# A change to a kernel

A Trainium2 kernel in raw Bass. Each change is traced through the code before it is run; then its result is given, and at the end why.

## The inputs

From the reference program:

~~~python
kernel_name = 'mk_decoder_postln_d1_seqx_r4_e5bc86'
~~~

The reference program's inputs, by name, type and shape:

~~~text
x: float32 [4, 512, 512]
ctx_1024: float32 [4, 512, 256]
L0_attn_wq: float32 [512, 2048]
L0_attn_wk: float32 [512, 2048]
L0_attn_wv: float32 [512, 2048]
L0_attn_conv_q_w: float32 [2048, 4]
L0_attn_conv_k_w: float32 [2048, 4]
L0_attn_conv_v_w: float32 [2048, 4]
L0_attn_A_log: float32 [16]
L0_attn_dt_bias: float32 [2048]
L0_attn_proxy_w: float32 [128, 128]
L0_attn_unc_w: float32 [512, 64]
L0_attn_head_embed: float32 [16, 4]
L0_attn_mlp_w1: float32 [8, 32]
L0_attn_mlp_b1: float32 [32]
L0_attn_mlp_w2: float32 [32, 32]
L0_attn_mlp_b2: float32 [32]
L0_attn_bb_w: float32 [32]
L0_attn_bb_b: float32 [1]
L0_attn_bd_w: float32 [32]
L0_attn_bd_b: float32 [1]
L0_attn_lam_w: float32 [32]
L0_attn_lam_b: float32 [1]
L0_attn_ab_w: float32 [32]
L0_attn_ab_b: float32 [1]
L0_attn_ad_w: float32 [32]
L0_attn_ad_b: float32 [1]
L0_attn_g1_w: float32 [512, 128]
L0_attn_g2_w: float32 [128, 2048]
L0_attn_g2_b: float32 [2048]
L0_attn_onorm_w: float32 [128]
L0_attn_wo: float32 [2048, 512]
L0_xattn_in_proj_w: float32 [512, 256]
L0_xattn_conv_w: float32 [512, 4]
L0_xattn_conv_b: float32 [512]
L0_xattn_x_proj_w: float32 [48, 512]
L0_xattn_dt_proj_w: float32 [512, 16]
L0_xattn_dt_proj_b: float32 [512]
L0_xattn_A_log: float32 [512, 16]
L0_xattn_D: float32 [512]
L0_ffn_Wg: float32 [1408, 512]
L0_ffn_Wu: float32 [1408, 512]
L0_ffn_Wd: float32 [512, 1408]
L0_ffn_Wr: float32 [8, 512]
L0_ffn_Ag: float32 [8, 16, 512]
L0_ffn_Bg: float32 [8, 1408, 16]
L0_ffn_Au: float32 [8, 16, 512]
L0_ffn_Bu: float32 [8, 1408, 16]
L0_ffn_Ad: float32 [8, 16, 1408]
L0_ffn_Bd: float32 [8, 512, 16]
~~~

## The kernel

This version passes the check below. Parts that the changes do not touch are left out, as marked.

~~~python
import math
from contextlib import ExitStack
import concourse.bass as bass
from concourse import mybir
F32 = mybir.dt.float32
I32 = mybir.dt.int32
ALU = mybir.AluOpType
ACT = mybir.ActivationFunctionType
AX_X = mybir.AxisListType.X
P = 128
B, T, D = 4, 512, 512
DC = D // P
TT = T // P
H = 16
BINS = 64
HID = 32
EPS = 1e-6
NORM_EPS = 1e-5
LEVELS = 7
HALF = P // 2
DI, DS, DR, CTX = 512, 16, 16, 256
ET = DI // P
DFF, E, R = 1408, 8, 16
FC = DFF // P
LORA_SCALE = 2.0
Q_SCALE = float(P) ** -0.5
LN_BINS_INV = 1.0 / math.log(BINS)
def spread(ap, shape):
    return ap.broadcast_to(shape)
def ssm_stage(nc, io):
    NB = 4
    with ExitStack() as ctx:
        def sb(name, shape):
            return ctx.enter_context(nc.sbuf_tensor("m_" + name, shape, F32))
        def ps(name, shape=(P, 512)):
            return ctx.enter_context(nc.psum_tensor("m_" + name, list(shape), F32))
        def sem(name):
            return ctx.enter_context(nc.semaphore("m_" + name))
        ident = sb("ident", [P, P])
# ... lines 40 to 42 left out
        cols = sb("cols", [P, ET, 4 + 1 + 1 + 1 + DS])
# ... lines 44 to 50 left out
        b_rows = sb("b_rows", [P, DS, T])
# ... lines 52 to 86 left out
        passed = sem("passed")
        with nc.Block() as block:
            @block.sync
            def _(sp):
# ... lines 91 to 107 left out
            def _(pe):
# ... lines 109 to 147 left out
            def _(act):
# ... lines 149 to 153 left out
                with act.Fori(0, B) as b:
# ... lines 155 to 158 left out
                    for et in range(ET):
# ... lines 160 to 162 left out
                        nc.scalar.activation(tap[:, et % 2], p_x[:, et % 2], ACT.Copy,
                                                          scale=cols[:, et, 3:4]).then_inc(tapped, 1)
# ... lines 165 to 183 left out
                    for et in range(ET):
                        act.wait_ge(delta_ready, b * ET + et + 1)
                        for n in range(DS):
# ... lines 187 to 189 left out
                            nc.scalar.activation(da[:, i % NB], delta[:, et], ACT.Exp,
                                                                scale=neg_a[:, et, n:n + 1]).then_inc(da_ready, 1)
                    act.drain().then_inc(rounds, 1)
            @block.vector
            def _(dve):
                dve.wait_ge(weights, 80)
                with dve.Fori(0, B) as b:
                    dve.wait_ge(rounds, 4 * b + 1)
                    for et in range(ET):
                        dve.wait_ge(tapped, b * ET + et + 1)
                        for s in range(1, 4):
                            last = nc.vector.scalar_tensor_tensor(
# ... lines 202 to 239 left out
            def _(pool):
# ... lines 241 to 257 left out
P_NORM, P_BETA_SLOW, P_BETA_FAST, P_LAMBDA, P_AMP_SLOW, P_AMP_FAST = range(6)
# ... lines 259 to 271 left out
def attn_stage(nc, io):
    with ExitStack() as ctx:
        def sb(name, shape, dt=F32):
            return ctx.enter_context(nc.sbuf_tensor("a_" + name, shape, dt))
        def sem(name):
            return ctx.enter_context(nc.semaphore("a_" + name))
        pb = ctx.enter_context(nc.psum_tensor("a_pb", [P, 8, 512], F32))
        ident = sb("ident", [P, P])
        ones = sb("ones", [P, HID])
        mean_w = sb("mean_w", [P, HID])
        eps_col = sb("eps_col", [P, 1])
# ... lines 283 to 295 left out
        with ExitStack() as once:
# ... lines 297 to 304 left out
            cols = sb1("cols", [P, 12, B * TT])
# ... lines 306 to 309 left out
            shifted = sem1("shifted")
# ... lines 311 to 319 left out
            with nc.Block() as block:
                @block.sync
                def _(sp):
# ... lines 323 to 333 left out
                def _(pool):
# ... lines 335 to 340 left out
                def _(pe):
# ... lines 342 to 360 left out
                def _(act):
# ... lines 362 to 379 left out
                def _(dve):
# ... lines 381 to 403 left out
                    nc.vector.tensor_reduce(cols[:, 1], ez, AX_X, ALU.add).then_inc(summed, 1)
# ... lines 405 to 415 left out
                    rows = work[:, 6].rearrange("p (t b m) -> p t b m", t=TT, b=B)
                    for tt in range(TT):
                        last = nc.vector.tensor_scalar(rows[:, tt], spread(ent[:, tt], [P, B, HID]),
                                                       LN_BINS_INV, None, ALU.mult)
                    last.then_inc(ent_rows, 1)
# ... lines 421 to 515 left out
        gate_ready = sem("gate_ready")
# ... lines 517 to 521 left out
        passed = sem("passed")
# ... lines 523 to 529 left out
        with nc.Block() as block:
            @block.sync
            def _(sp):
                sp.sem_inc(o_stored, 1)
                sp.dma_start(w_qkv[:], io["w_qkv"][0]).then_inc(w_in, 16)
                sp.sem_inc(rounds, 1)
# ... lines 536 to 546 left out
            def _(pe):
# ... lines 548 to 560 left out
                with pe.Fori(0, H) as h:
# ... lines 562 to 583 left out
                    for bn, bp, bi, lv, bs, step in slots():
                        if bn is not None and step < 6:
# ... lines 586 to 592 left out
                            w, rows = (sel[q, :], rnorm[q, :]) if step == P_NORM else (w_out[q, step - 1], hf[q, :])
                            nc.tensor.matmul(pb[:, piece_bank(bn, step)], w, rows, start=True, stop=True).then_inc(piece_sum, 1)
# ... lines 595 to 614 left out
                        if bi is not None:
# ... lines 616 to 619 left out
                            pe.sem_inc(passed, 1)
# ... lines 621 to 678 left out
                        if bi is not None and lv:
                            hs = 1 << lv
                            pe.wait_ge(w_ready, h * IW * B + IW * bi + lv)
                            pe.sem_inc(passed, 1)
# ... lines 683 to 726 left out
                    for b in range(B):
                        if b:
                            pe.wait_ge(gate_ready, h * B + b)
# ... lines 730 to 734 left out
            def _(act):
                def tap(g, t):
# ... lines 737 to 740 left out
                    nc.scalar.activation(work[:, CONV + t % 2], pb[:, PROJ[t]], ACT.Copy,
                                         scale=taps[:, 4 * i + 3:4 * i + 4]).then_inc(tapped, 1)
                def silu(g, t):
                    b, i = ORDER[t]
                    act.wait_ge(convolved, g * TILES + t + 1)
                    nc.scalar.activation((ks[:, b, 0], bv[:, b, 0], nq[:, b, 0, QUERY])[i], work[:, CONV + t % 2],
                                         ACT.Silu).then_inc(silued, 1)
# ... lines 748 to 754 left out
                with act.Fori(0, H) as h:
# ... lines 756 to 768 left out
                    for n, dst in enumerate((EN, VN, VHN, KN)):
                        last = nc.scalar.activation(work[:, dst], pb[:, 2 + n], ACT.Sqrt)
                    last.then_inc(rooted, 1)
# ... lines 772 to 779 left out
                    nc.scalar.activation(hf[:], pb[:, 1], ACT.Silu, bias=small[:, 5:6]).then_inc(hf_ready, 1)
# ... lines 781 to 783 left out
                    act.sem_inc(passed, 1)
                    for bn, bp, bi, lv, bs, step in slots():
                        if bn is not None and 1 <= step <= 5:
# ... lines 787 to 795 left out
                            dst = gates[:, step - 1] if step <= P_LAMBDA else e1[:, bn % 2, step - P_AMP_SLOW]
                            nc.scalar.activation(dst, pb[:, piece_bank(bn, step)], ACT.Sigmoid,
                                                                  bias=b_out[:, step - 1:step]).then_inc(piece_used, 1)
                        if bn is not None and step == 6:
                            act.drain()
                            nc.scalar.activation(e1[:, bn % 2], e1[:, bn % 2], ACT.Exp,
                                                                scale=cur[:, C_DECAY:C_DECAY + 1]).then_inc(e1_ready, 1)
# ... lines 803 to 837 left out
                    act.sem_inc(passed, 1)
# ... lines 839 to 843 left out
                    nc.scalar.activation(work[:, 4], pb[:, BANK_N], ACT.Sqrt, bias=eps_col[:]).then_inc(o_root, 1)
                    for b in range(B):
                        act.wait_ge(gate_sum, h * B + b + 1)
                        nc.scalar.activation(work[:, 6 + b], pb[:, GATE_BANKS[b]], ACT.Sigmoid,
                                             bias=cur[:, C_G2B:C_G2B + 1]).then_inc(gate_ready, 1)
# ... lines 849 to 854 left out
            def _(dve):
                nc.vector.memset(w_sb[:], 0.0)
                dve.drain().then_inc(cleared, 1)
                def convolve(g, t):
# ... lines 859 to 861 left out
                    for s in range(1, 4):
                        last = nc.vector.scalar_tensor_tensor(
# ... lines 864 to 867 left out
                    last.then_inc(convolved, 1)
# ... lines 869 to 873 left out
                with dve.Fori(0, H) as h:
                    dve.wait_ge(rounds, 5 * h + 5)
                    nc.vector.tensor_copy(cur[:].unsqueeze(1), head_cols[:, bass.ds(h, 1), :]).then_inc(cur_ready, 1)
                    dve.drain()
                    for b in range(B):
# ... lines 879 to 883 left out
                        nc.vector.tensor_tensor(work[:, V_VH + b % 2], bv[:, b, 0], pb[:, b % 2], ALU.mult).then_inc(err_ready, 1)
# ... lines 885 to 902 left out
                    nc.vector.scalar_tensor_tensor(
                        work[:, FEAT], work[:, L1P], small[:, 3:4], work[:, FEAT], ALU.mult, ALU.add).then_inc(feat_ready, 1)
# ... lines 905 to 908 left out
                    nc.vector.tensor_copy(taps[:].unsqueeze(1), head_cols[:, bass.ds(h + 1, 1), 0:12]).then_inc(taps_ready, 1)
                    for bn, bp, bi, lv, bs, step in slots():
                        if bn is not None:
                            if step == P_NORM:
                                dve.wait_ge(piece_sum, h * 6 * B + 6 * bn + 1)
                                nc.vector.tensor_tensor(ks[:, bn, 0], ks[:, bn, 0],
                                                                         pb[:, BANK_N], ALU.mult).then_inc(piece_used, 1)
# ... lines 916 to 923 left out
                            if step == 5:
                                for rate in (SLOW, FAST):
                                    last = nc.vector.scalar_tensor_tensor(
                                        nq[:, bn, rate, NEG_K], ks[:, bn, 0], -1.0, gates[:, P_BETA_SLOW - 1 + rate],
                                        ALU.mult, ALU.mult)
                                last.then_inc(nq_ready, 1)
                        if bp is not None:
                            dve.drain()
                            dve.wait_ge(product, h * PS * B + PS * bp + step + 1)
                            if step == 0:
# ... lines 934 to 937 left out
                                nc.vector.tensor_tensor(
                                    apt[:, bp % 3, :, QUERY], products.rearrange("p r (c t) -> p (r c) t", c=TT),
                                    spread(ident[:].unsqueeze(1), [P, PAIRS, P]), ALU.mult).then_inc(kept, 1)
                                dve.wait_ge(e1_ready, h * B + bp + 1)
                                for rate in (SLOW, FAST):
                                    last = nc.vector.tensor_tensor(
                                        nq[:, bp, rate], nq[:, bp, rate],
                                        spread(e1[:, bp % 2, rate:rate + 1], [P, 2, T]), ALU.mult)
                                last.then_inc(nq_decayed, 1)
                            else:
# ... lines 948 to 951 left out
                                dve.sem_inc(passed, 1)
# ... lines 953 to 955 left out
                                for rate in (SLOW, FAST):
                                    part = right(nq[:, bp, rate], hs)
                                    last = nc.vector.tensor_tensor(
# ... lines 959 to 961 left out
                                nc.vector.tensor_tensor(tot_of(bp, level + 1), pairs[:, :, 0],
                                                                         pairs[:, :, 1], ALU.mult).then_inc(nq_decayed, 1)
# ... lines 964 to 967 left out
                                dve.sem_inc(passed, 1)
                                nc.vector.copy_predicated(right(apt[:, bp % 3, :, NEG_K], hs), level_mask,
                                                          compact(level_products[:, :, NEG_K], hs)).then_inc(kept, 1)
                        if bs is not None and step % 2 == 1 and step < PS - 1:
                            c = step // 2
                            dve.wait_ge(s_sum, h * TT * B + TT * bs + c + 1)
                            for rate in (SLOW, FAST):
                                part = pb[:, BANK_S, rate * P:(rate + 1) * P]
                                if c == 0:
                                    last = nc.vector.tensor_copy(state[:, rate], part)
                                else:
                                    i = rate * TT + c
                                    last = nc.vector.scalar_tensor_tensor(
                                        state[:, rate], state[:, rate], tot_chunk[:, bs, i:i + 1], part,
                                        ALU.mult, ALU.add)
                            last.then_inc(state_ready, 1)
                        if bi is not None and lv == 0:
                            dve.wait_ge(xy_ready, h * B + bi + 1)
                            dve.wait_ge(w_sum, h * IS * B + IS * bi + 1)
                            dve.sem_inc(passed, 1)
# ... lines 988 to 994 left out
                        if bi is not None and lv:
                            hs = 1 << lv
                            dve.wait_ge(xy_sum, h * IW * B + IW * bi + lv)
                            dve.sem_inc(passed, 1)
# ... lines 999 to 1013 left out
                    for b in range(B):
# ... lines 1015 to 1018 left out
                        dve.wait_ge(gate_ready, h * B + b + 1)
                        nc.vector.tensor_tensor(o_t[:, b], o_t[:, b], work[:, 6 + b], ALU.mult).then_inc(o_ready, 1)
                    dve.drain().then_inc(rounds, 1)
            @block.gpsimd
            def _(pool):
                pool.sem_inc(rounds, 1)
                with pool.Fori(0, H) as h:
                    pool.wait_ge(rounds, 5 * h + 5)
                    pool.wait_ge(hf_ready, h + 1)
                    for bn, bp, bi, lv, bs, step in slots():
                        if bn is not None and step == 0:
                            pool.wait_ge(piece_used, h * 6 * B + 6 * bn + 1)
                            pool.sem_inc(passed, 1)
                            nc.gpsimd.tensor_copy(ks[:, bn, 1], ks[:, bn, 0]).then_inc(k_copied, 1)
                        if bp is not None and step == 0:
                            if bp >= 3:
                                pool.wait_ge(w_sum, h * IS * B + IS * (bp - 2))
                                pool.sem_inc(passed, 1)
# ... lines 1037 to 1041 left out
                            pool.sem_inc(passed, 1)
# ... lines 1043 to 1045 left out
                        if bp is not None and step >= 1:
# ... lines 1047 to 1054 left out
                            nc.gpsimd.tensor_tensor(part, part, spread(blocks, [P, T // hs, hs]),
                                                                     ALU.mult).then_inc(ks_decayed, 1)
                        if bn is not None and step == 4:
# ... lines 1058 to 1060 left out
                            nc.gpsimd.tensor_tensor(bv[:, bn, SLOW], bv[:, bn, SLOW],
                                                                   gates[:, P_BETA_SLOW - 1], ALU.mult).then_inc(bv_ready, 1)
                    pool.drain().then_inc(rounds, 1)
def norm_deviation(act, stats, eps_col, var_ready, dev_ready, due):
    act.wait_ge(var_ready, due)
    act.activation(stats[:, :, 6:7], stats[:, :, 7:8], ACT.Sqrt, bias=eps_col[:]).then_inc(dev_ready, 1)
def norm_rows(dve, sums, stats, out, var_ready, dev_ready, due):
# ... lines 1068 to 1078 left out
    for i in range(sums.shape[1]):
        last = dve.tensor_scalar(out[:, i], sums[:, i], stats[:, i, 8:9], stats[:, i, 6:7],
                                 ALU.subtract, ALU.mult)
    return last
def block_stage(nc, io):
    with ExitStack() as ctx:
        def sb(name, shape, dt=F32):
            return ctx.enter_context(nc.sbuf_tensor("b_" + name, shape, dt))
        def sem(name):
            return ctx.enter_context(nc.semaphore("b_" + name))
        pb = ctx.enter_context(nc.psum_tensor("b_pb", [P, 8, 512], F32))
        GROUPS, GH = 4, H // 4
        NORMS = 2
        ident = sb("ident", [P, P])
        eps_col = sb("eps_col", [P, 1])
# ... lines 1094 to 1100 left out
        x2 = sb("x2", [P, TT, D])
        x2_t = sb("x2_t", [P, DC, T])
# ... lines 1103 to 1110 left out
        eps_ready = sem("eps_ready")
# ... lines 1112 to 1117 left out
        turned = sem("turned")
# ... lines 1119 to 1123 left out
        with nc.Block() as block:
            @block.sync
            def _(sp):
                sp.dma_start(ident[:], io["ident"]).then_inc(weights, 16)
                sp.dma_start(w_o[:], io["w_o"]).then_inc(weights, 16)
                for s in (*o_used, x_used, y_used, x2_t_ready, x2_stored, x2_t_stored):
                    sp.sem_inc(s, 1)
# ... lines 1131 to 1142 left out
            def _(pe):
                pe.wait_ge(weights, 32)
                def project(b, groups):
                    for g in groups:
                        pe.wait_ge(o_in[g], 16 * (b + 1))
                        for k in range(GH):
                            for tt in range(TT):
                                first, last = g + k == 0, g * GH + k == H - 1
# ... lines 1151 to 1153 left out
                def turn_gated(b):
# ... lines 1155 to 1160 left out
                    mm.then_inc(turned, 1)
# ... lines 1162 to 1180 left out
            def _(act):
                act.wait_ge(eps_ready, 1)
                with act.Fori(0, B) as b:
                    norm_deviation(act, stats, eps_col, var_ready, dev_ready, NORMS * b + 1)
                    act.wait_ge(x1_ready, b + 1)
                    nc.scalar.activation(gated[:], x1[:], ACT.Silu).then_inc(silu_ready, 1)
                    norm_deviation(act, stats, eps_col, var_ready, dev_ready, NORMS * b + 2)
                    act.wait_ge(x2_ready, b + 1)
                    act.dma_start(io["x2_rows"][b], x2[:]).then_inc(x2_stored, 16)
                    act.wait_ge(x2_turned, b + 1)
                    act.wait_ge(x2_t_stored, 16 * b + 1)
                    nc.scalar.copy(x2_t[:], pb[:, 4:4 + DC]).then_inc(x2_t_ready, 1)
                    act.wait_ge(x2_t_ready, b + 2)
                    act.dma_start(io["x2_t"][b], x2_t[:]).then_inc(x2_t_stored, 16)
            @block.vector
            def _(dve):
                nc.vector.memset(eps_col[:], NORM_EPS).then_inc(eps_ready, 1)
                with dve.Fori(0, B) as b:
                    dve.wait_ge(x_loaded, 16 * (b + 1))
                    dve.wait_ge(attn_sum, b + 1)
                    nc.vector.tensor_tensor(sums[:], x_in[:], pb[:, 0:TT], ALU.add).then_inc(x_used, 1)
                    norm_rows(dve, sums, stats, x1, var_ready, dev_ready, NORMS * b + 1).then_inc(x1_ready, 1)
                    dve.wait_ge(silu_ready, b + 1)
                    dve.wait_ge(y_loaded, 16 * (b + 1))
                    nc.vector.tensor_tensor(gated[:], y_in[:], gated[:], ALU.mult)
                    dve.drain().then_inc(y_used, 1)
                    dve.drain().then_inc(gated_ready, 1)
                    dve.wait_ge(x2_stored, 16 * b + 1)
                    dve.wait_ge(turned, b + 1)
# ... lines 1210 to 1216 stand in the diff
            return ctx.enter_context(nc.sbuf_tensor("f_" + name, shape, dt))
        def sem(name):
            return ctx.enter_context(nc.semaphore("f_" + name))
# ... lines 1220 to 1261 stand in the diff
        lora_weights = sem("lora_weights")
# ... lines 1263 to 1276 stand in the diff
        gate_ready = sem("gate_ready")
        h_ready = sem("h_ready")
        down_sum = sem("down_sum")
        down_ready = sem("down_ready")
        out_sum = sem("out_sum")
        var_ready = sem("var_ready")
        dev_ready = sem("dev_ready")
# ... lines 1284 to 1299 stand in the diff
                    sp.dma_start(w_gu[:, :, :, cols], io["w_gu"][:, :, :, cols]).then_inc(loaded, 16)
# ... lines 1301 to 1414 stand in the diff
                    dve.drain()
                    nc.vector.tensor_tensor(probs[:, 0], s, spread(probs[:, 2, :, 0:1], [P, TT, E]),
                                                          ALU.subtract).then_inc(shifted, 1)
                    dve.wait_ge(exped, b + 1)
                    nc.vector.tensor_reduce(probs[:, 3, :, 0], probs[:, 1], AX_X, ALU.add)
                    dve.drain()
                    nc.vector.reciprocal(probs[:, 4, :, 0], probs[:, 3, :, 0])
                    dve.drain()
                    nc.vector.tensor_tensor(probs[:, 5], probs[:, 1], spread(probs[:, 4, :, 0:1], [P, TT, E]), ALU.mult)
                    dve.drain()
                    other = spread(probs[:, 5].unsqueeze(2), [P, TT, E, E])
                    own = spread(probs[:, 5].unsqueeze(3), [P, TT, E, E])
                    more = compare[:, 0].rearrange("p t (a c) -> p t a c", a=E)
                    same = compare[:, 1].rearrange("p t (a c) -> p t a c", a=E)
                    nc.vector.tensor_tensor(more, other, own, ALU.is_gt)
                    nc.vector.tensor_tensor(same, other, own, ALU.is_equal)
                    dve.drain()
                    nc.vector.tensor_tensor(compare[:, 1], compare[:, 1],
                                            spread(before[:].rearrange("p a c -> p (a c)").unsqueeze(1), [P, TT, E * E]),
                                            ALU.mult)
                    dve.drain()
                    nc.vector.tensor_tensor(more, more, same, ALU.add)
# ... lines 1437 to 1465 stand in the diff
    def pack(x):
        return np.ascontiguousarray(x)
    def rows(x, n):
        return pack(x.reshape(n, P, -1).transpose(1, 0, 2))
    ident = np.eye(P, dtype=np.float32)
    out = {"ident": ident}
    out["ctx_t"] = pack(a["ctx_1024"].transpose(0, 2, 1).reshape(B, 2, P, T).transpose(0, 2, 1, 3))
    out["ssm_in_w"] = rows(a["xattn_in_proj_w"].T, 2)
    out["ssm_x_w"] = rows(a["xattn_x_proj_w"].T, ET)
    out["ssm_dt_w"] = pack(a["xattn_dt_proj_w"].T)
    out["ssm_cols"] = rows(np.concatenate([
        a["xattn_conv_w"], a["xattn_conv_b"][:, None], a["xattn_dt_proj_b"][:, None], a["xattn_D"][:, None],
        a["xattn_A_log"]], axis=1), ET)
    out["x_t"] = rows(a["x"].reshape(B * T, D).T, DC)
    out["g1"] = rows(a["attn_g1_w"], DC)
    out["unc"] = rows(a["attn_unc_w"], DC)
    out["proxy"] = pack(a["attn_proxy_w"])
    out["mlp_w2"] = pack(a["attn_mlp_w2"])
    out["w1_embed"] = pack(np.tile(a["attn_mlp_w1"][4:8], (1, B)))
    out["embed_t"] = pack(a["attn_head_embed"].T)
    out["small"] = pack(np.concatenate([
        np.tile(a["attn_mlp_w1"][0:4].T, (B, 1)),
        np.tile(np.stack([a["attn_mlp_b1"], a["attn_mlp_b2"]], 1), (B, 1)),
        np.tile(np.stack([a["attn_" + n + "_w"] for n in ("bb", "bd", "lam", "ab", "ad")], 1), (B, 1)),
        np.tile(np.stack([a["attn_" + n + "_b"] for n in ("bb", "bd", "lam", "ab", "ad")], 1), (P, 1)),
        a["attn_onorm_w"][:, None],
        np.tile(a["attn_A_log"][None, :], (P, 1)),
        a["attn_dt_bias"].reshape(H, P).T], axis=1))
    taps = [a["attn_conv_" + n + "_w"].reshape(H, P, 4) for n in "kvq"]
    out["head_cols"] = pack(np.concatenate(taps + [a["attn_g2_b"].reshape(H, P, 1)], axis=2).transpose(1, 0, 2))
    heads = np.stack([a["attn_w" + n].reshape(DC, P, H, P).transpose(2, 1, 0, 3) for n in "kvq"], axis=2)
    out["w_qkv"] = pack(np.concatenate([heads, np.zeros_like(heads[:1])]))
    out["g2"] = pack(a["attn_g2_w"].reshape(P, H, P).transpose(1, 0, 2))
    token = np.arange(P)[:, None]
    upper, lower = [], []
    for level in range(LEVELS):
        h = 1 << level
        block = (np.arange(HALF) // h)[None, :]
        upper.append((token // h == 2 * block).astype(np.int32))
        lower.append((token // h == 2 * block + 1).astype(np.int32))
    out["mask_u"] = pack(np.stack(upper, 1))
    out["mask_l"] = pack(np.stack(lower, 1))
    sel = np.zeros((P, P), np.float32)
    sel[::32] = 1.0
    out["sel"] = sel
    out["x_rows"] = pack(a["x"].reshape(B, TT, P, D).transpose(0, 2, 1, 3))
    out["w_o"] = rows(a["attn_wo"], H)
# ... lines 1513 to 1537 stand in the diff
    import numpy as np
    import concourse.bacc as _bacc
    from concourse.bass_utils import run_bass_kernel_spmd as _run
    nc = _bacc.Bacc("TRN2", target_bir_lowering=False, num_devices=1)
    arrays = layouts(inputs, np)
    io = {n: nc.dram_tensor("in_" + n, a.shape, mybir.dt.from_np(a.dtype), kind="ExternalInput").ap()
          for n, a in arrays.items()}
    for name, shape in (("y_ssm", (B, ET, P, T)), ("attn_o", (H, P, B * T)), ("x2_rows", (B, P, TT, D)),
                        ("x2_t", (B, P, DC, T))):
        io[name] = nc.dram_tensor(name, shape, F32, kind="Internal").ap()
    io["out"] = nc.dram_tensor("out_0_dram", (B, P, TT, D), F32, kind="ExternalOutput").ap()
    ssm_stage(nc, io)
    attn_stage(nc, io)
    block_stage(nc, io)
    mlp_stage(nc, io)
    r = _run(nc, [{"in_" + n: a for n, a in arrays.items()}], core_ids=[0])
    out = r.results[0]["out_0_dram"]
    return np.ascontiguousarray(out.transpose(0, 2, 1, 3)).reshape(B, T, D)
~~~

## The check

Each version is built for the chip and then run in the instruction-level simulator with its race detector on. The run must end, and the outputs must be finite and agree with the reference within bounds. A version can fail by a data race, a semaphore race, a deadlock, NaN or inf, wrong values, a read of memory that it has not written, or a refusal by the build. The simulator fills memory that was never written with NaN and refuses most reads of bytes that still belong to an earlier tile.

## Change 1, to the kernel above

~~~diff
--- before.py
+++ after.py
@@ -1210,7 +1210,6 @@
                     nc.vector.tensor_tensor(sums[:], x1[:], pb[:, 4:8], ALU.add)
                     norm_rows(dve, sums, stats, x2, var_ready, dev_ready, NORMS * b + 2).then_inc(x2_ready, 1)
                     dve.drain()
-SECOND = (1, 2, 3, 4, 5, 6, 0)
 def mlp_stage(nc, io):
     with ExitStack() as ctx:
         def sb(name, shape, dt=F32):
@@ -1220,42 +1219,42 @@
         pb = ctx.enter_context(nc.psum_tensor("f_pb", [P, 8, 512], F32))
         ident = sb("ident", [P, P])
         eps_col = sb("eps_col", [P, 1])
-        signs = sb("signs", [P, 2])
         before = sb("before", [P, E, E])
         w_gu = sb("w_gu", [P, 2, DC, DFF])
         w_d = sb("w_d", [P, FC, D])
         w_r = sb("w_r", [P, DC, E])
-        a_gu = sb("a_gu", [P, 2, 2, DC, P])
-        b_gu = sb("b_gu", [P, 2, 2, DFF])
-        a_d = sb("a_d", [P, FC, E, 2 * R])
+        a_gu = sb("a_gu", [P, 2, DC, P])
+        b_gu = sb("b_gu", [P, 2, DFF])
+        a_d = sb("a_d", [P, FC, P])
         b_d = sb("b_d", [P, D])
-        x2_t = sb("x2_t", [P, DC, T])
-        rank_rows = sb("rank_rows", [P, 2, 2, T])
-        probs = sb("probs", [P, 8, TT, E])
+        x2_t = sb("x2_t", [P, 2, DC, T])
+        rank_rows = sb("rank_rows", [P, 2, T])
+        probs = sb("probs", [P, 11, TT, E])
         compare = sb("compare", [P, 2, TT, E * E])
-        e_w = sb("e_w", [P, TT, P])
-        e_w_t = sb("e_w_t", [P, T])
+        wide = sb("wide", [P, 4, TT, P])
+        chosen = sb("chosen", [P, 2, 2, T])
+        share = sb("share", [P, 2, T])
         gate = sb("gate", [P, 3, T])
         h_base = sb("h_base", [P, FC, T])
         h_lora = sb("h_lora", [P, 4, T])
         x2 = sb("x2", [P, TT, D])
         outs = sb("outs", [P, TT, D])
-        down = sb("down", [P, T])
+        down = sb("down", [P, 2, T])
         stats = sb("stats", [P, TT, 10])
-        DOWN, SCORES = 6, 7
+        SCORES, RANKS, DOWN = 4, 4, 6
+        MASK_BANKS = (6, 7, 4, 5)
         NORMS = 1
         items = []
         for first in range(0, FC, 3):
             group = range(first, min(first + 3, FC))
-            for e in range(-1, E):
-                items += [(e, c, c - first) for c in group]
-        number = {(e, c): n for n, (e, c, _) in enumerate(items)}
+            for slot in range(-1, 2):
+                items += [(slot, c, c - first) for c in group]
         last_in = {}
         held = {}
-        for n, (e, c, j) in enumerate(items):
+        for n, (slot, c, j) in enumerate(items):
             last_in[n] = held.get(j)
             held[j] = n
-        lora_items = [n for n, (e, c, j) in enumerate(items) if e >= 0]
+        lora_items = [n for n, (slot, c, j) in enumerate(items) if slot >= 0]
         NI, NL, LAG, RING = len(items), len(lora_items), 2, 4
         first_weights = sem("first_weights")
         base_weights = sem("base_weights")
@@ -1263,14 +1262,14 @@
         last_weights = sem("last_weights")
         x2_t_in = sem("x2_t_in")
         x2_in = sem("x2_in")
-        x2_t_used = sem("x2_t_used")
         eps_ready = sem("eps_ready")
         scores = sem("scores")
         shifted = sem("shifted")
         exped = sem("exped")
-        e_w_ready = sem("e_w_ready")
-        e_w_turned = sem("e_w_turned")
-        e_w_t_ready = sem("e_w_t_ready")
+        wide_ready = sem("wide_ready")
+        turned = sem("turned")
+        chosen_ready = sem("chosen_ready")
+        share_ready = sem("share_ready")
         rank_sum = sem("rank_sum")
         rank_ready = sem("rank_ready")
         item_sum = sem("item_sum")
@@ -1284,16 +1283,12 @@
         out_ready = sem("out_ready")
         stored = sem("stored")
         added = sem("added")
-        passed = sem("passed")
         with nc.Block() as block:
             @block.sync
             def _(sp):
-                sp.sem_inc(added, 1)
-                sp.sem_inc(stored, 1)
-                for dst, src in ((w_r, "w_r"), (a_gu, "a_gu"), (signs, "signs"), (ident, "ident"), (before, "before")):
+                for dst, src in ((w_r, "w_r"), (a_gu, "a_gu"), (ident, "ident"), (before, "before")):
                     sp.dma_start(dst[:], io[src]).then_inc(first_weights, 16)
-                sp.dma_start(x2_t[:], io["x2_t"][0]).then_inc(x2_t_in, 16)
-                sp.dma_start(x2[:], io["x2_rows"][0]).then_inc(x2_in, 16)
+                sp.dma_start(x2_t[:, 0], io["x2_t"][0]).then_inc(x2_t_in, 16)
                 for at in range(0, FC * P, 3 * P):
                     cols = slice(at, min(at + 3 * P, FC * P))
                     loaded = base_weights if at == 0 else last_weights
@@ -1301,114 +1296,135 @@
                     if at == 0:
                         for dst, src in ((b_gu, "b_gu"), (a_d, "a_d")):
                             sp.dma_start(dst[:], io[src]).then_inc(lora_weights, 16)
-                for dst, src in ((w_d, "w_d"), (b_d, "b_d")):
-                    sp.dma_start(dst[:], io[src]).then_inc(last_weights, 16)
-                with sp.Fori(1, B) as b:
-                    sp.wait_ge(x2_t_used, b)
-                    sp.dma_start(x2_t[:], io["x2_t"][b]).then_inc(x2_t_in, 16)
-                    sp.wait_ge(added, b + 1)
+                sp.dma_start(w_d[:], io["w_d"]).then_inc(last_weights, 16)
+                sp.dma_start(b_d[:], io["b_d"]).then_inc(last_weights, 16)
+                sp.dma_start(x2[:], io["x2_rows"][0]).then_inc(x2_in, 16)
+                for b in range(1, B):
+                    sp.wait_ge(scores, b)
+                    if b >= 2:
+                        sp.wait_ge(item_sum, (b - 1) * NI)
+                    sp.dma_start(x2_t[:, b % 2], io["x2_t"][b]).then_inc(x2_t_in, 16)
+                    sp.wait_ge(added, b * TT)
                     sp.dma_start(x2[:], io["x2_rows"][b]).then_inc(x2_in, 16)
                     sp.wait_ge(out_ready, b)
                     sp.dma_start(io["out"][b - 1], outs[:]).then_inc(stored, 16)
                 sp.wait_ge(out_ready, B)
                 sp.dma_start(io["out"][B - 1], outs[:]).then_inc(stored, 16)
-                sp.wait_ge(stored, 16 * B + 1)
+                sp.wait_ge(stored, 16 * B)
             @block.tensor
             def _(pe):
-                pe.wait_ge(first_weights, 16 * 5)
-                with pe.Fori(0, B) as b:
+                pe.wait_ge(first_weights, 16 * 4)
+                def score(b):
                     pe.wait_ge(x2_t_in, 16 * (b + 1))
+                    if b:
+                        pe.wait_ge(h_ready, b * NI)
                     for tt in range(TT):
                         for k in range(DC):
-                            mm = nc.tensor.matmul(pb[:, SCORES, tt * E:(tt + 1) * E], x2_t[:, k, tt * P:(tt + 1) * P],
+                            mm = nc.tensor.matmul(pb[:, SCORES, tt * E:(tt + 1) * E], x2_t[:, b % 2, k, tt * P:(tt + 1) * P],
                                                   w_r[:, k], start=(k == 0), stop=(k == DC - 1))
                     mm.then_inc(scores, 1)
-                    pe.wait_ge(added, b + 1)
-                    for n in range(4):
+                def rank(b):
+                    pe.wait_ge(shifted, b + 1)
+                    for side in range(2):
                         for k in range(DC):
-                            mm = nc.tensor.matmul(pb[:, n], a_gu[:, n // 2, n % 2, k], x2_t[:, k],
+                            mm = nc.tensor.matmul(pb[:, RANKS + side], a_gu[:, side, k], x2_t[:, b % 2, k],
                                                   start=(k == 0), stop=(k == DC - 1))
                         mm.then_inc(rank_sum, 1)
-                    pe.wait_ge(rank_ready, b * 4 + 4)
+                def turn(b):
+                    pe.wait_ge(wide_ready, b + 1)
+                    pe.wait_ge(rank_ready, 2 * b + 2)
+                    for q in range(4):
+                        for tt in range(TT):
+                            mm = nc.tensor.transpose(pb[:, MASK_BANKS[q], tt * P:(tt + 1) * P], wide[:, q, tt], ident[:])
+                    mm.then_inc(turned, 1)
+                score(0)
+                rank(0)
+                turn(0)
+                for b in range(B):
                     def down_project(m):
                         n = lora_items[m]
-                        e, c, _ = items[n]
+                        slot, c, _ = items[n]
                         pe.wait_ge(h_ready, b * NI + n + 1)
-                        q = slice(32 * (e // 2), 32 * (e // 2) + 32)
-                        nc.tensor.matmul(
-                            pb[q, DOWN], a_d[:, c, e], h_lora[:, m % RING],
-                            start=(c == 0 and e % 2 == 0), stop=(c == FC - 1 and e % 2 == 1), skip_group_check=True).then_inc(down_sum, 1)
+                        nc.tensor.matmul(pb[:, DOWN + slot], a_d[:, c], h_lora[:, (b * NL + m) % RING],
+                                         start=(c == 0), stop=(c == FC - 1), skip_group_check=True).then_inc(down_sum, 1)
                     m = 0
-                    for n, (e, c, j) in enumerate(items):
+                    for n, (slot, c, j) in enumerate(items):
                         if last_in[n] is not None:
                             pe.wait_ge(h_ready, b * NI + last_in[n] + 1)
-                        if n == 0:
-                            pe.wait_ge(base_weights, 16)
+                        elif b and j < 2:
+                            pe.wait_ge(added, (b - 1) * TT + 2 * j + 2)
+                        elif j == 2:
+                            pe.wait_ge(share_ready, 2 * b + 2)
                         if n == 3:
-                            pe.wait_ge(lora_weights, 16 * 2)
-                        if n == number[-1, 3]:
-                            pe.wait_ge(last_weights, 16 * 5)
+                            pe.wait_ge(chosen_ready, b + 1)
+                        if b == 0:
+                            if n == 0:
+                                pe.wait_ge(base_weights, 16)
+                            if n == 3:
+                                pe.wait_ge(lora_weights, 16 * 2)
+                            if n == 9:
+                                pe.wait_ge(last_weights, 16 * 5)
                         cols = slice(c * P, (c + 1) * P)
                         for side in range(2):
                             out = pb[:, 2 * j + side]
-                            if e < 0:
+                            if slot < 0:
                                 for k in range(DC):
-                                    mm = nc.tensor.matmul(out, w_gu[:, side, k, cols], x2_t[:, k],
+                                    mm = nc.tensor.matmul(out, w_gu[:, side, k, cols], x2_t[:, b % 2, k],
                                                           start=(k == 0), stop=(k == DC - 1), skip_group_check=True)
                             else:
-                                arr, q = (1, 3) if e == 0 else (0, e // 2) if e % 2 else (1, e // 2 - 1)
-                                q = slice(32 * q, 32 * q + 32)
-                                mm = nc.tensor.matmul(out, b_gu[q, side, arr, cols], rank_rows[q, side, arr],
+                                mm = nc.tensor.matmul(out, b_gu[:, side, cols], chosen[:, side, slot],
                                                       start=False, stop=True, skip_group_check=True)
                         mm.then_inc(item_sum, 1)
                         if n >= LAG and items[n - LAG][0] >= 0:
                             down_project(m)
                             m += 1
-                        if n == 6:
-                            pe.wait_ge(e_w_ready, b + 1)
-                            for tt in range(TT):
-                                mm = nc.tensor.matmul(pb[:, SCORES, tt * P:(tt + 1) * P], e_w[:, tt], ident[:],
-                                                      start=True, stop=True)
-                            mm.then_inc(e_w_turned, 1)
-                    pe.drain().then_inc(x2_t_used, 1)
                     while m < NL:
                         down_project(m)
                         m += 1
-                    pe.wait_ge(h_ready, b * NI + NI)
+                    if b + 1 < B:
+                        score(b + 1)
                     for tt in range(TT):
+                        if tt == 0:
+                            pe.wait_ge(h_ready, b * NI + NI)
                         for c in range(FC):
                             nc.tensor.matmul(pb[:, tt], h_base[:, c, tt * P:(tt + 1) * P], w_d[:, c],
                                              start=(c == 0), stop=False)
                         if tt == 0:
                             pe.wait_ge(down_ready, b + 1)
-                        mm = nc.tensor.matmul(pb[:, tt], down[:, tt * P:(tt + 1) * P], b_d[:],
-                                              start=False, stop=True)
-                    mm.then_inc(out_sum, 1)
+                        nc.tensor.matmul(pb[:, tt], down[:, 0, tt * P:(tt + 1) * P], b_d[:],
+                                         start=False, stop=True).then_inc(out_sum, 1)
+                        if tt == 1 and b + 1 < B:
+                            rank(b + 1)
+                    if b + 1 < B:
+                        turn(b + 1)
             @block.scalar
             def _(act):
-                act.wait_ge(first_weights, 16 * 5)
-                act.wait_ge(eps_ready, 1)
-                with act.Fori(0, B) as b:
-                    for n in range(4):
-                        act.wait_ge(rank_sum, b * 4 + n + 1)
-                        nc.scalar.activation(rank_rows[:, n // 2, n % 2], pb[:, n], ACT.Copy,
-                                                              scale=signs[:, n % 2:n % 2 + 1]).then_inc(rank_ready, 1)
+                def choose(b):
                     act.wait_ge(shifted, b + 1)
                     nc.scalar.activation(probs[:, 1], probs[:, 0], ACT.Exp).then_inc(exped, 1)
-                    for n, (e, c, j) in enumerate(items):
+                    for side in range(2):
+                        act.wait_ge(rank_sum, 2 * b + side + 1)
+                        nc.scalar.copy(rank_rows[:, side], pb[:, RANKS + side]).then_inc(rank_ready, 1)
+                def keep_share(b):
+                    act.wait_ge(turned, b + 1)
+                    for slot in range(2):
+                        nc.scalar.copy(share[:, slot], pb[:, MASK_BANKS[2 + slot]]).then_inc(share_ready, 1)
+                choose(0)
+                keep_share(0)
+                act.wait_ge(eps_ready, 1)
+                for b in range(B):
+                    for n, (slot, c, j) in enumerate(items):
                         act.wait_ge(item_sum, b * NI + n + 1)
-                        if n >= 3:
+                        if b * NI + n >= 3:
                             act.wait_ge(h_ready, b * NI + n - 2)
-                        nc.scalar.activation(gate[:, n % 3], pb[:, 2 * j], ACT.Silu).then_inc(gate_ready, 1)
-                        if n == 8:
-                            act.wait_ge(e_w_turned, b + 1)
-                            nc.scalar.activation(e_w_t[:], pb[:, SCORES], ACT.Copy, scale=LORA_SCALE).then_inc(e_w_t_ready, 1)
+                        nc.scalar.activation(gate[:, (b * NI + n) % 3], pb[:, 2 * j], ACT.Silu).then_inc(gate_ready, 1)
+                    if b + 1 < B:
+                        choose(b + 1)
+                        keep_share(b + 1)
                     norm_deviation(act, stats, eps_col, var_ready, dev_ready, NORMS * b + 1)
             @block.vector
             def _(dve):
-                nc.vector.memset(eps_col[:], NORM_EPS).then_inc(eps_ready, 1)
-                dve.wait_ge(first_weights, 16 * 5)
-                with dve.Fori(0, B) as b:
+                def route(b):
                     dve.wait_ge(scores, b + 1)
                     s = pb[:, SCORES, 0:TT * E].rearrange("p (t e) -> p t e", e=E)
                     nc.vector.tensor_reduce(probs[:, 2, :, 0], s, AX_X, ALU.max)
@@ -1437,29 +1453,59 @@
                     dve.drain()
                     nc.vector.tensor_reduce(probs[:, 6], more, AX_X, ALU.add)
                     dve.drain()
-                    nc.vector.tensor_scalar(probs[:, 6], probs[:, 6], 1.5, None, ALU.is_lt)
-                    dve.drain()
-                    nc.vector.tensor_tensor(probs[:, 7], probs[:, 5], probs[:, 6], ALU.mult)
-                    dve.drain()
-                    nc.vector.tensor_copy(e_w[:].rearrange("p t (e r) -> p t e r", r=R),
-                                                          spread(probs[:, 7].unsqueeze(3), [P, TT, E, R])).then_inc(e_w_ready, 1)
+                    for slot in range(2):
+                        nc.vector.tensor_scalar(probs[:, 7 + slot], probs[:, 6], float(slot), LORA_SCALE,
+                                                ALU.is_equal, ALU.mult)
+                    dve.drain()
+                    for slot in range(2):
+                        nc.vector.tensor_tensor(probs[:, 9 + slot], probs[:, 5], probs[:, 7 + slot], ALU.mult)
+                    nc.vector.tensor_tensor(probs[:, 8], probs[:, 8], probs[:, 7], ALU.subtract)
+                    dve.drain()
+                    for q in range(4):
+                        last = nc.vector.tensor_copy(wide[:, q].rearrange("p t (e r) -> p t e r", r=R),
+                                                     spread(probs[:, 7 + q].unsqueeze(3), [P, TT, E, R]))
+                    last.then_inc(wide_ready, 1)
+                def choose(b):
+                    dve.wait_ge(turned, b + 1)
+                    dve.wait_ge(rank_ready, 2 * b + 2)
+                    for slot in range(2):
+                        for side in range(2):
+                            last = nc.vector.tensor_tensor(chosen[:, side, slot], rank_rows[:, side],
+                                                           pb[:, MASK_BANKS[slot]], ALU.mult)
+                    last.then_inc(chosen_ready, 1)
+                nc.vector.memset(eps_col[:], NORM_EPS).then_inc(eps_ready, 1)
+                dve.wait_ge(first_weights, 16 * 4)
+                route(0)
+                choose(0)
+                for b in range(B):
                     m = 0
-                    for n, (e, c, j) in enumerate(items):
+                    for n, (slot, c, j) in enumerate(items):
                         dve.wait_ge(gate_ready, b * NI + n + 1)
                         dst = h_base[:, c]
-                        if e >= 0:
-                            dst = h_lora[:, m % RING]
-                            if m >= RING:
+                        if slot >= 0:
+                            dst = h_lora[:, (b * NL + m) % RING]
+                            if b * NL + m >= RING:
                                 dve.wait_ge(down_sum, b * NL + m - RING + 1)
                             m += 1
-                        nc.vector.tensor_tensor(dst, gate[:, n % 3], pb[:, 2 * j + 1], ALU.mult).then_inc(h_ready, 1)
+                        elif b:
+                            dve.wait_ge(out_sum, b * TT)
+                        nc.vector.tensor_tensor(dst, gate[:, (b * NI + n) % 3], pb[:, 2 * j + 1], ALU.mult).then_inc(h_ready, 1)
+                    dve.wait_ge(share_ready, 2 * b + 2)
                     dve.wait_ge(down_sum, b * NL + NL)
-                    dve.wait_ge(e_w_t_ready, b + 1)
-                    nc.vector.tensor_tensor(down[:], e_w_t[:], pb[:, DOWN], ALU.mult).then_inc(down_ready, 1)
-                    dve.wait_ge(out_sum, b + 1)
+                    for slot in range(2):
+                        nc.vector.tensor_tensor(down[:, slot], share[:, slot], pb[:, DOWN + slot], ALU.mult)
+                    dve.drain()
+                    nc.vector.tensor_tensor(down[:, 0], down[:, 0], down[:, 1], ALU.add).then_inc(down_ready, 1)
+                    if b + 1 < B:
+                        route(b + 1)
                     dve.wait_ge(x2_in, 16 * (b + 1))
-                    dve.wait_ge(stored, 16 * b + 1)
-                    nc.vector.tensor_tensor(outs[:], x2[:], pb[:, 0:TT], ALU.add).then_inc(added, 1)
+                    if b:
+                        dve.wait_ge(stored, 16 * b)
+                    for tt in range(TT):
+                        dve.wait_ge(out_sum, b * TT + tt + 1)
+                        nc.vector.tensor_tensor(outs[:, tt], x2[:, tt], pb[:, tt], ALU.add).then_inc(added, 1)
+                    if b + 1 < B:
+                        choose(b + 1)
                     norm_rows(dve, outs, stats, outs, var_ready, dev_ready, NORMS * b + 1).then_inc(out_ready, 1)
 def layouts(inputs, np):
     a = {k.replace("L0_", ""): np.asarray(v) for k, v in inputs.items()}
@@ -1513,25 +1559,12 @@
     out["w_gu"] = pack(np.stack([rows(a["ffn_W" + n].T, DC) for n in "gu"], 1))
     out["w_d"] = rows(a["ffn_Wd"].T, FC)
     out["w_r"] = rows(a["ffn_Wr"].T, DC)
-    def second(x):
-        return np.concatenate([x[list(SECOND)], np.zeros_like(x[:1])])
-    def a_rows(x):
-        return rows(x.reshape(E * R, D).T, DC)
     def b_rows(x):
         return x.transpose(0, 2, 1).reshape(E * R, -1)
-    out["a_gu"] = pack(np.stack([np.stack([a_rows(a["ffn_A" + n]), a_rows(second(a["ffn_A" + n]))], 1)
-                                 for n in "gu"], 1))
-    out["b_gu"] = pack(np.stack([np.stack([b_rows(a["ffn_B" + n]), b_rows(second(a["ffn_B" + n]))], 1)
-                                 for n in "gu"], 1))
-    a_d = np.zeros((P, FC, E, 2, R), np.float32)
-    for e in range(E):
-        a_d[:, :, e, e % 2] = rows(a["ffn_Ad"][e].T, FC)
-    out["a_d"] = pack(a_d.reshape(P, FC, E, 2 * R))
+    out["a_gu"] = pack(np.stack([rows(a["ffn_A" + n].reshape(E * R, D).T, DC) for n in "gu"], 1))
+    out["b_gu"] = pack(np.stack([b_rows(a["ffn_B" + n]) for n in "gu"], 1))
+    out["a_d"] = rows(a["ffn_Ad"].reshape(E * R, DFF).T, FC)
     out["b_d"] = pack(b_rows(a["ffn_Bd"]))
-    signs = np.full((E, R, 2), LORA_SCALE, np.float32)
-    signs[0::2, :, 0] = -LORA_SCALE
-    signs[0:6:2, :, 1] = -LORA_SCALE
-    out["signs"] = pack(signs.reshape(P, 2))
     out["before"] = pack(np.tile(np.tril(np.ones((E, E), np.float32), -1)[None], (P, 1, 1)))
     return out
 def kernel(**inputs):
~~~

### Trace

1. The diff, hunk by hunk.
- `SECOND` is removed.
- Buffers: `a_gu` [P,2,DC,P], `b_gu` [P,2,DFF], `a_d` [P,FC,P], `x2_t` doubled, `probs` with 11 rows, `down` [P,2,T], new `wide`, `chosen`, `share`. Banks: SCORES 4, RANKS 4-5, DOWN 6-7, MASK_BANKS (6,7,4,5). Items: 11 chunks × 3 slots, NI=33, NL=22.
- Semaphores: new `wide_ready`, `turned`, `chosen_ready`, `share_ready`; `x2_t_used`, `passed` and the `e_w_*` ones are gone.
- SP: no priming increments, four first weights, python loop with new waits.
- PE: `score`, `rank`, `turn`; `out_sum` per tt.
- ACT: `choose`, `keep_share`.
- DVE: `route`, `choose`, two-slot `down`, `added` per tt.
- `layouts`: flat LoRA arrays.

2. SBUF, bytes per partition: ident 512, before 256, w_gu 45056, w_d 22528, w_r 128, a_gu 4096, b_gu 11264, a_d 5632, b_d 2048, x2_t 16384, rank_rows 4096, probs 1408, compare 2048, wide 8192, chosen 8192, share 4096, gate 6144, h_base 22528, h_lora 8192, x2 8192, outs 8192, down 4096, stats 160. Sum about 193,450, some 19 KiB under 208 KiB.

3. Weight counts. `first_weights`: 4 DMAs, 64. `last_weights`: at=384, 768, 1152 plus `w_d`, `b_d`, 80 = 16*5. `lora_weights`: 32. Item 9 is (-1, c=3), the first user of columns 384 on. Every wait asks for the full count.

4. `x2_t_in`: can two DMAs be in flight together? DMA b follows `sp.wait_ge(scores, b)`, and `score(b-1)` began with `pe.wait_ge(x2_t_in, 16 * b)`. So DMA b-1 has landed. For b=2, slot 0 is overwritten after `item_sum` ≥ 33, all items of batch 0; `score(0)` and `rank(0)` are earlier matmuls. The Trainium skill, page "TensorE: Matmul & The Clock Gate", states that matmuls start and end in program order. Closed.
`x2_in`: DMA b follows `added` ≥ 4b, whose adds waited `x2_in` ≥ 16b. `stored`: store b-1 needs `out_ready` ≥ b, raised after `dve.wait_ge(stored, 16*(b-1))`. Final 64 = four stores. One DMA at a time on each.

5. Bank 4 in the prologue. `score(0)` writes it; DVE reads `s` in the max, drains, then the subtract raises `shifted`. `rank(0)` waits `shifted` ≥ 1 before writing banks 4, 5. ACT copies after `rank_sum` 1, 2. `turn(0)` waits `rank_ready` ≥ 2, then writes 6, 7, 4, 5. After `turned`, DVE reads banks 6, 7 (MASK_BANKS[0..1]) and ACT reads 4, 5 (MASK_BANKS[2..3]): different banks. Item 2 (j=2, banks 4, 5) waits `share_ready` ≥ 2b+2. First `down_project` comes at n=5, after `chosen_ready` at n=3, so banks 6, 7 are free.

6. Item banks. Item 3 accumulates into bank 0/1 after `h_ready` ≥ 1, meaning DVE read bank 1 for item 0, having waited `gate_ready`, so ACT's read of bank 0 is done. The last group has c=9, 10: items 27-32 with j=0, 1; `last_in[27]`=24, `last_in[28]`=25. For b≥1, item 0 waits `added` ≥ 4(b-1)+2 (banks 0, 1 read), item 1 waits +4 (banks 2, 3). Each base item opens its bank with `start=(k == 0)`, and the slot items add to it, one group per bank.

7. Batch boundary on PE. `score(b+1)` waits `h_ready` ≥ 33(b+1), so bank 4's last reader (item 26) is done. `rank(b+1)` waits `shifted` ≥ b+2. Does `turn(b+1)` overwrite banks 6, 7 before the `down` multiplies read them? PE already passed `down_ready` ≥ b+1 at tt=0, raised after a drain behind those multiplies. DOWN groups: slot 0 in bank 6 and slot 1 in bank 7, start at c=0, stop at c=10, separate banks. The multiply waits `down_sum` ≥ 22(b+1).

8. Reused SBUF.
- `wide`: `route(b+1)` follows DVE `choose(b)`, which waited `turned` ≥ b+1.
- `rank_rows`: ACT rewrites after `rank_sum` of b+1; PE had passed `chosen_ready` ≥ b+1 at n=3.
- `share`: rewritten after `turned` ≥ b+2, which follows `down_ready`.
- `chosen`: rewritten after `turned` ≥ b+2, behind all items of b on PE.
- `probs[:, 1]`: ACT writes after `shifted`, which is raised after a drain.
- `h_base`: `dve.wait_ge(out_sum, b * TT)`. `down` is written after that wait.
- Rings: `gate` index (33b+n)%3 with `h_ready` ≥ 33b+n-2; `h_lora` index (22b+m)%4 agrees on both engines, b=1, m=0 gives slot 2 and waits `down_sum` ≥ 19.

9. Same-engine neighbours on DVE. `probs[:, 9+slot]` reads `probs[:, 8]`, then the subtract overwrites it with no drain: a write after a read on a queue that the Trainium skill, page "PSUM — Partial Sum Buffer", calls strict FIFO. The VectorE page warns about read-after-write; here `probs[:, 7]`, `probs[:, 8]` were drained before, and a drain precedes the `wide` copies. The adds into `outs` lead to `norm_rows`, whose first lines (1068-1078) are left out; the verdict does not rest on them. Between batches, `route(b+1)` drains before `outs` is rewritten, and `stored` ≥ 16b covers the store.

10. Deadlock at the boundary. PE: score(b+1), tt0 (needs `down_ready`), tt1, rank (needs `shifted`), tt2, tt3, turn (needs `wide_ready`, `rank_ready`). DVE: down, route (needs `scores`, `exped`), adds (need `out_sum`), choose (needs `turned`), norm (needs `dev_ready`). ACT: exp (needs `shifted`), rank copies, keep_share, norm_deviation. `turn` needs nothing after route; `turned` precedes both ACT's norm and DVE's. SP: `x2_t` DMA b needs `scores` ≥ b and items of b-2, all before `score(b)`, but it also follows `out_ready` ≥ b-1 on SP. That is the norm of batch b-2, finished before batch b-1's DVE items. No cycle. For b=1, `x2` DMA needs `added` ≥ 4, independent of it.

11. Values. `probs[:, 6]` holds each expert's rank 0..7, exact small integers. Rows 7, 8 are 2·onehot of rank 0 and rank 1; rows 9, 10 are 2·p·onehot; row 8 becomes 2(m1−m0). Transposed, rows are (e r), matching `a_gu` output partitions (DC, P with E*R=128). Slot 0 adds B·(rank·2m0): base plus expert 0's term. Slot 1 adds B·(rank·2(m1−m0)): base plus expert 1's term. `down` = Σ 2·p·m_slot·(A_d h_slot), then `b_d`. The old code gave 2·p·(rank<1.5) per expert: the same sum. `a_d` = rows of (DFF, 128) gives [P,FC,128], as declared.

12. Legality. The fp32 transposes write a [128,128] fp32 slice of PSUM from SBUF `wide` with SBUF `ident`; four per bank, nothing accumulates onto them. Each DVE op has one PSUM input. `tensor_scalar` takes two immediates. `wide` rows 0..3 are all written before `wide_ready`. `score` writes columns 0:32 and `s` reads those.

13. Weighing. No certain fault was found: counts match, banks are handed over by semaphores, the arithmetic equals the old form. The riskiest new access is the reuse of banks 4 and 5 across scores, ranks, masks and j=2 items, closed by `pe.wait_ge(shifted, b + 1)`, `pe.wait_ge(rank_ready, 2 * b + 2)` and `pe.wait_ge(share_ready, 2 * b + 2)`. A residual risk is the undrained overwrite of `probs[:, 8]` being flagged as a race. The forecast is a pass.

Verdict before the run: it passes the check (chance of passing: 66 in 100).

### Result

The version passed the check.

## Why change 1 passed

A near version failed with a semaphore race:

~~~text
SemaphoreRace: PE (I-6702) waits for semaphore $227 f_x2_t_in >= 16, which can be met by SP (I-6668) (incremented it to 16) and also by SP (I-6678) (incremented it to 32): on hardware the wait may pass after either.
~~~

From that version to this one:

~~~diff
--- before.py
+++ after.py
@@ -1301,4 +1301,5 @@
                 sp.dma_start(x2[:], io["x2_rows"][0]).then_inc(x2_in, 16)
                 for b in range(1, B):
+                    sp.wait_ge(scores, b)
                     if b >= 2:
                         sp.wait_ge(item_sum, (b - 1) * NI)
~~~

The easiest place to break is the SP loop, where `x2_t` became double-buffered but both slots still count on one semaphore, `x2_t_in`. For b=1 the free slot needs no wait for data, and `sp.wait_ge(item_sum, (b - 1) * NI)` applies only for b >= 2. Without `sp.wait_ge(scores, b)` the load of `x2_t[:, 1]` is issued with nothing ordering it after the load of `x2_t[:, 0]` or after PE's `pe.wait_ge(x2_t_in, 16 * (b + 1))` in `score(0)`. The near version's message shows this: PE (I-6702) waits for `f_x2_t_in` >= 16, which I-6668 (to 16) and I-6678 (to 32) can both meet; only the `x2_t` loads raise this semaphore, 16 each, so these are the loads for batches 0 and 1.

With the line, load b is issued only after `score(b-1)` raised `scores`, so after PE passed `x2_t_in` >= 16b, and one load is in flight at a time. The old code got this from `sp.wait_ge(x2_t_used, b)`, which the change removed.

The rule is the message's: a wait must not be open to being met by either of two increments in flight together. The Trainium skill, page "DMA: Bandwidth & Descriptors", agrees: two DMAs in flight on one semaphore can fill each other's count, leaving stale data. The reuse of banks 4 to 7 is ordered by `shifted`, `rank_ready`, `share_ready`, `chosen_ready`, `down_ready` and `h_ready`. Not run on a chip.

The trace in hindsight. Step 4 decided it: it asked whether two `x2_t_in` DMAs could be in flight and closed on `sp.wait_ge(scores, b)`, the line the near version lacks. Step 13 ranked banks 4 and 5 as riskiest instead. Step 10 says DMA b "follows `out_ready` ≥ b-1 on SP. That is the norm of batch b-2, finished before batch b-1's DVE items", which holds. Two sentences are too wide, and neither changes the verdict. Step 9 says `route(b+1)` drains before `outs` is rewritten, but no `route` runs in the last batch; there the `dve.drain()` before the `down` add and `dve.wait_ge(stored, 16 * b)` come first. Step 12's "one PSUM input" should read at most one: the `down` add has none. Step 9 left `norm_rows` to left-out lines. The pass settles, for the simulator only, that the undrained overwrite of `probs[:, 8]` and the adds into `outs` ahead of `norm_rows` were not flagged.

To carry over. When a change double-buffers a DMA destination but keeps one completion semaphore for both slots, check for each trip, the first prefetch included, that the next `dma_start` is ordered after the previous load's increment or after the consumer's wait for it.
